# A change to a kernel

A Trainium2 kernel in raw Bass. Each change is traced through the code before it is run; then its result is given, and at the end why.

## The inputs

The reference program's inputs, by name, type and shape:

~~~text
x: float32 [32, 100, 256]
ctx_1024: float32 [32, 361, 256]
L0_xattn_Wq: float32 [256, 256]
L0_xattn_bq: float32 [256]
L0_xattn_Wk: float32 [256, 256]
L0_xattn_bk: float32 [256]
L0_xattn_Wv: float32 [256, 256]
L0_xattn_bv: float32 [256]
L0_xattn_gamma: float32 [256]
L0_xattn_beta: float32 [256]
L0_ffn_ln_g: float32 [256]
L0_ffn_ln_b: float32 [256]
L0_ffn_rW: float32 [256, 8]
L0_ffn_rb: float32 [8]
L0_ffn_W1: float32 [8, 256, 512]
L0_ffn_b1: float32 [8, 512]
L0_ffn_W2: float32 [8, 512, 256]
L0_ffn_b2: float32 [8, 256]
~~~

## The kernel

This version passes the check below. Parts that the changes do not touch are left out, as marked.

~~~python
import concourse.bass as bass
from concourse import mybir
from contextlib import ExitStack
FP32 = mybir.dt.float32
BF16 = mybir.dt.bfloat16
I32 = mybir.dt.int32
U32 = mybir.dt.uint32
ALU = mybir.AluOpType
ACT = mybir.ActivationFunctionType
AXIS = mybir.AxisListType
B, Q, D = 32, 100, 256
KEYS = 361
H, DH = 16, 16
E, HF = 8, 512
EPS = 1e-5
KT = 3
KPAD = KT * 128
LAST = KEYS - 2 * 128
PROD = [0, 0, 0, 1, 1, 2]
QPART = [0, 1, 2, 0, 1, 0]
ROWS = 16 * len(PROD)
MROWS = ROWS + 3
# ... lines 23 to 28 stand in the diff
class Batch:
    def __init__(self, turn, c):
        self.index = turn * 3 + c if c or isinstance(turn, int) else turn * 3
        self.slot = c % 3
        self.turn = turn + c // 3 if c // 3 else turn
        self.known = isinstance(turn, int)
    def valid(self):
        return not self.known or 0 <= self.index < B
class Tile:
    def __init__(self, turn, c):
        self.known = isinstance(turn, int)
        self.base, self.c = turn, c
        self.index = turn * 2 + c if c or self.known else turn * 2
        self.slot = c % 2
        self.turn = turn + c // 2 if c // 2 else turn
    def later(self, n):
        return Tile(self.base, self.c + n)
def after(eng, sem, value):
# ... lines 47 to 52 stand in the diff
    with eng.Fori(first, 10) as turn:
        for r in range(3):
            iteration(turn, r)
    for i in range(30, 35):
        iteration(0, i)
def build(nc, x, ctx_t, wq_t, bq, wk_t, bk, wv_t, bv, gamma, beta, ln_g, ln_b, rw, rb, w1, b1, w2, b2,
          ident_d, route_c, sum_c, kscr, qscr, zscr, zf_d, y_d, out):
    es = ExitStack()
    with es:
        def sem(name):
            return es.enter_context(nc.semaphore(name))
        def sb(stack, name, shape, dt=FP32):
            return stack.enter_context(nc.sbuf_tensor(name, shape, dt))
        def pb(stack, name, shape, dt=FP32):
            return stack.enter_context(nc.psum_tensor(name, shape, dt))
        x_all = sb(es, "x_all", [Q, B, D])
# ... lines 69 to 73 left out
        mean0 = sb(es, "mean0", [Q, B])
        rstd0 = sb(es, "rstd0", [Q, B])
        x_loaded = [sem(f"x_loaded{k}") for k in range(4)]
        const_loaded = sem("const_loaded")
        N_CONST = 13
        w1_loaded = sem("w1_loaded")
        x2_step = sem("x2_step")
# ... lines 81 to 85 left out
        att = ExitStack()
        with att:
            stats0 = sb(att, "stats0", [Q, B, 6])
            ln0 = [sb(att, f"ln0_{k}", [Q, B]) for k in range(4)]
            ct = sb(att, "ct", [128, 3, 2, KPAD])
            wq_s = sb(att, "wq_s", [128, 2, D])
            wk_s = sb(att, "wk_s", [128, 2, D])
            wv_s = sb(att, "wv_s", [128, 2, D])
            bq_s = sb(att, "bq_s", [128, 2])
            bk_s = sb(att, "bk_s", [128, 2])
            bv_s = sb(att, "bv_s", [128, D])
# ... lines 97 to 107 stand in the diff
            v_aug = sb(att, "v_aug", [128, 3, KT * H, 32])
            negmax = sb(att, "negmax", [Q, H])
            m_part = sb(att, "m_part", [H, 3, Q], BF16)
            m_rest = sb(att, "m_rest", [H, Q])
            p_t = sb(att, "p_t", [128, 4, 4 * Q])
            zt_s = sb(att, "zt_s", [128, G * Q])
            den = sb(att, "den", [Q, H])
            rden = sb(att, "rden", [Q, H])
            zn = sb(att, "zn", [Q, H, DH])
            z_in = sb(att, "z_in", [Q, 3, D])
# ... lines 118 to 123 stand in the diff
            rstd = sb(att, "rstd", [Q, 1])
            half = sb(att, "half", [Q, 1])
            zf_s = sb(att, "zf_s", [Q, 3, D])
            zft = sb(att, "zft", [128, 2 * Q])
            s_row = [pb(att, f"s_row{k}", [128, 512]) for k in range(2)]
            s_t = [pb(att, f"s_t{k}", [128, 512]) for k in range(2)]
            pj = [pb(att, f"pj{k}", [128, 512]) for k in range(2)]
            zt = pb(att, "zt", [128, 512])
            tr = pb(att, "tr", [128, 512])
            ctx_loaded = [sem(f"ctx_loaded{k}") for k in range(3)]
# ... lines 134 to 140 left out
            d_ready, dt_done, dt_copied = sem("d_ready"), sem("dt_done"), sem("dt_copied")
            q_done, k_done, v_done = sem("q_done"), sem("k_done"), sem("v_done")
            qh_ready, qm_ready, kh_ready, km_ready = sem("qh_ready"), sem("qm_ready"), sem("kh_ready"), sem("km_ready")
            q_rest_ready, q_low_ready = sem("q_rest_ready"), sem("q_low_ready")
            k_rest_ready, k_low_ready = sem("k_rest_ready"), sem("k_low_ready")
            v_biased, v_neg_ready, v_ready = sem("v_biased"), sem("v_neg_ready"), sem("v_ready")
            s_row_done, max_done = sem("s_row_done"), sem("max_done")
            mt_done, m_step = sem("mt_done"), sem("m_step")
            s_t_done, exp_done, p_ready, pv_done = sem("s_t_done"), sem("exp_done"), sem("p_ready"), sem("pv_done")
            zt_copied, zrow_done, z_step, tail_step = sem("zt_copied"), sem("zrow_done"), sem("z_step"), sem("tail_step")
            zf_stored = [sem(f"zf_stored{k}") for k in range(3)]
# ... lines 152 to 159 stand in the diff
            def _(sp):
                sp.dma_start(ident[:], ident_d).then_inc(const_loaded, 16)
                sp.dma_start(wq_s[:], wq_t).then_inc(const_loaded, 16)
                sp.dma_start(wk_s[:], wk_t).then_inc(const_loaded, 16)
                sp.dma_start(wv_s[:], wv_t).then_inc(const_loaded, 16)
                sp.dma_start(bq_s[:], bq).then_inc(const_loaded, 16)
                sp.dma_start(bk_s[:], bk).then_inc(const_loaded, 16)
                sp.dma_start(bv_s[:], bv.unsqueeze(0).broadcast_to([128, D])).then_inc(const_loaded, 16)
                for dst, src in zip(row_c, (gamma, beta, ln_g, ln_b)):
                    sp.dma_start(dst[:], src.unsqueeze(0).broadcast_to([Q, D])).then_inc(const_loaded, 16)
                sp.dma_start(rw_s[:], rw.rearrange("(c p) e -> p c e", p=128)).then_inc(const_loaded, 16)
                sp.dma_start(rb_s[:], rb.unsqueeze(0).broadcast_to([Q, E])).then_inc(const_loaded, 16)
                xv = x.rearrange("b q d -> q b d")
                for k in range(4):
                    sp.dma_start(x_all[:, 8 * k:8 * k + 8, :], xv[:, 8 * k:8 * k + 8, :]).then_inc(x_loaded[k], 16)
                def iteration(turn, i):
                    a, m, d, f = (Batch(turn, i + k) for k in (2, 1, -1, -3))
                    if f.valid():
# ... lines 178 to 250 stand in the diff
                def project(b, item):
                    if item == 0:
                        pe.wait_ge(d_ready, b.index + 1)
                        after(pe, v_biased, 2 * b.index - 1)
                        for c in range(2):
                            last = nc.tensor.transpose(pj[0][:, c * Q:c * Q + Q], drow[:, c * 128:c * 128 + 128], ident[0:Q, 0:Q])
                        last.then_inc(dt_done, 1)
# ... lines 258 to 265 left out
                    elif item < 4:
# ... lines 267 to 271 left out
                        for c in range(2):
                            last = nc.tensor.matmul(pj[t][:, 0:KEYS], wk_s[:, c, t * 128:t * 128 + 128],
                                                    ct[:, b.slot, c, 0:KEYS], start=(c == 0), stop=(c == 1))
                        last.then_inc(k_done, 1)
                    else:
                        n = item - 4
                        pe.wait_ge(k_rest_ready, 2 * b.index + 1 + n)
                        for kt in ((0, 1), (2,))[n]:
                            for c in range(2):
                                last = nc.tensor.matmul(pj[n][:, kt % 2 * D:kt % 2 * D + D], ct[:, b.slot, c, kt * 128:kt * 128 + 128],
                                                        wv_s[:, c, :], start=(c == 0), stop=(c == 1))
# ... lines 283 to 305 stand in the diff
                    if g == 0:
                        pe.wait_ge(v_ready, b.index + 1)
                        after(pe, zt_copied, b.index)
                    pe.wait_ge(p_ready, NG * b.index + g + 1)
                    kt, grp = g % KT, g // KT
                    n = LAST if kt == KT - 1 else 128
                    for j in range(4):
# ... lines 313 to 330 stand in the diff
                def router(f):
                    pe.wait_ge(zft_copied, f.index + 1)
                    for c in range(2):
# ... lines 334 to 360 stand in the diff
                def copy_parts(a, item):
                    if item == 0:
                        act.wait_ge(dt_done, a.index + 1)
                        after(act, q_done, a.index)
# ... lines 365 to 407 stand in the diff
                v = nc.vector
                dve.wait_ge(x_loaded[0], 16)
                dve.wait_ge(x_loaded[1], 16)
                dve.wait_ge(x_loaded[2], 16)
                dve.wait_ge(x_loaded[3], 16)
                dve.wait_ge(const_loaded, 16 * N_CONST)
                with dve.Fori(0, B) as b:
                    v.bn_stats(stats0[:, b, :], x_all[:, b, :]).then_inc(stats0_done, 1)
# ... lines 416 to 430 left out
                def rsqrt(step, out_, var, a, b_):
                    step(v.tensor_scalar(a.bitcast(I32), var.bitcast(I32), 1, None, ALU.logical_shift_right))
                    step(v.tensor_scalar(out_.bitcast(I32), a.bitcast(I32), -1.0, float(MAGIC), ALU.mult, ALU.add))
                    for _ in range(3):
                        step(v.tensor_tensor(a, out_, out_, ALU.mult))
                        step(v.tensor_tensor(a, a, var, ALU.mult))
# ... lines 437 to 481 stand in the diff
                        after(dve, mt_done, b.index)
                    v.tensor_reduce(negmax[:, h:h + 1], s_row[h % 2][0:Q, 0:KEYS], AXIS.X, ALU.max, negate=True).then_inc(max_done, 1)
                def max_parts(b):
                    n = M_STEPS * b.index
                    dve.wait_ge(mt_done, b.index + 1)
                    p = Batch(b.turn, b.slot - 1) if not b.known else Batch(0, b.index - 1)
                    if p.valid():
                        dve.wait_ge(m_stacked[p.slot], 48 * p.turn + 48)
                    v.tensor_copy(m_part[:, 0], tr[0:H, 0:Q]).then_inc(m_step, 1)
                    dve.wait_ge(m_step, n + 1)
                    v.tensor_tensor(m_rest[:], tr[0:H, 0:Q], m_part[:, 0], ALU.subtract).then_inc(m_step, 1)
                    dve.wait_ge(m_step, n + 2)
                    v.tensor_copy(m_part[:, 1], m_rest[:]).then_inc(m_step, 1)
                    dve.wait_ge(m_step, n + 3)
# ... lines 496 to 502 stand in the diff
                    dve.wait_ge(zrow_done, b.index + 1)
                    v.tensor_scalar(den[:], heads[:, :, DH], TINY, None, ALU.max).then_inc(z_step, 1)
                    dve.wait_ge(z_step, n + 1)
                    v.reciprocal(rden[:], den[:]).then_inc(z_step, 1)
                    dve.wait_ge(z_step, n + 2)
                    p = Batch(b.turn, b.slot - 1) if not b.known else Batch(0, b.index - 1)
                    if p.valid():
                        dve.wait_ge(z_stored[p.slot], 16 * p.turn + 16)
                    v.tensor_tensor(zn[:], heads[:, :, 0:DH], rden[:].unsqueeze(2).broadcast_to([Q, H, DH]),
                                    ALU.mult).then_inc(z_step, 1)
                def tail(b, part):
                    n = TAIL * b.index + TAIL_AT[part]
                    k = [n]
                    def step(ins):
                        k[0] += 1
                        ins.then_inc(tail_step, 1)
                        dve.wait_ge(tail_step, k[0])
                    def statistics(src):
                        step(v.bn_stats(st6[:], src))
# ... lines 522 to 576 stand in the diff
            w2_s = sb(ffn, "w2_s", [128, 4, E, D])
            b1_s = sb(ffn, "b1_s", [128, E, HF])
            b2_s = sb(ffn, "b2_s", [128, E, D])
            cst = sb(ffn, "cst", [Q, E + B + 128 + B])
# ... lines 581 to 686 left out
                def step(k):
                    more = not k.known or k.index + 1 < NT
                    e = expert(k.later(1)) if more else None
                    if not k.known or k.index + 2 < NT:
                        rows_transposed(k.later(2))
                    if more:
                        up(k.later(1), e)
                    hidden_transposed(k)
                    if not k.known or k.index >= 1:
                        down(k.later(-1))
# ... lines 697 to 715 left out
                def step(k):
                    if not k.known or k.index + 2 < NT:
                        up(k.later(2))
                    act.wait_ge(ht_done, k.index + 1)
                    after(act, down_done, k.index - 1)
                    nc.scalar.activation(hidt[:, k.slot], p_ht[k.slot][:], ACT.Copy).then_inc(ht_copied, 1)
                    if not k.known or k.index + 1 < NT:
                        gelu(k.later(1))
# ... lines 724 to 743 left out
                def step(k):
                    if not k.known or k.index + 4 < NT:
                        gather(k.later(4))
                    if k.known and k.index == 0:
                        return
                    k = k.later(-1)
                    pool.wait_ge(y_ready, k.index + 1 if k.known else scatters[k.slot])
                    pool.reg_add(scatters[1 - k.slot], scatters[k.slot], 1)
                    pool.indirect_dma_start(y_d, bass.IndirectOffsetOnAxis(idx_s[:, k.slot:k.slot + 1], 0), ys[:, k.slot, :], None,
                                            bounds_check=2 * B * Q - 1, oob_is_err=False).then_inc(scattered[k.slot], 16)
# ... lines 754 to 761 left out
                def step(ins):
                    n[0] += 1
                    ins.then_inc(route_step, 1)
                    dve.wait_ge(route_step, n[0])
# ... lines 766 to 882 left out
        with end:
# ... lines 884 to 897 left out
            def _(act):
                for m in range(PARTS):
                    act.wait_ge(sum_step, 2 * W * (m + 1))
                    act.dma_start(ov[:, m * W:m * W + W], x_all[:, m * W:m * W + W]).then_inc(out_stored, 16)
                act.wait_ge(out_stored, 16 * PARTS)
            @blk.vector
            def _(dve):
                for m in range(PARTS):
                    dve.wait_ge(y_loaded[m], 32)
                    for c in range(2):
                        for j in range(W):
# ... lines 909 to 928 stand in the diff
        "w1": p["ffn_W1"], "b1": p["ffn_b1"], "w2": p["ffn_W2"], "b2": p["ffn_b2"],
        "ident_d": np.eye(128, dtype=np.float32),
        "route_c": np.concatenate([np.tile(np.concatenate([np.arange(E, 0, -1), 128 * np.arange(B), np.arange(128)]), (Q, 1)),
                                   1 + np.arange(B) * Q + np.arange(Q)[:, None]], 1).astype(np.float32),
        "sum_c": np.concatenate([np.triu(np.ones((Q, Q)), 1), np.ones((Q, Q))], 1).astype(np.float32),
# ... lines 934 to 941 stand in the diff
    args["out"] = nc.dram_tensor("out_x", [B, Q, D], FP32, kind="ExternalOutput").ap()
    build(nc, **args)
    r = run_bass_kernel_spmd(nc, [{"in_" + k: np.ascontiguousarray(a) for k, a in arrays.items()}], core_ids=[0])
    return r.results[0]["out_x"]
~~~

## The check

Each version is built for the chip and then run in the instruction-level simulator with its race detector on. The run must end, and the outputs must be finite and agree with the reference within bounds. A version can fail by a data race, a semaphore race, a deadlock, NaN or inf, wrong values, a read of memory that it has not written, or a refusal by the build. The simulator fills memory that was never written with NaN and refuses most reads of bytes that still belong to an earlier tile.

## Change 1, to the kernel above

~~~diff
--- before.py
+++ after.py
@@ -23,6 +23,7 @@
 G = 4
 NG = G * KT
 TINY = 1e-30
+SCORES_LAG, GUARD_LAG, VALUES_LAG = 4, 5, 7
 MAGIC = 0x5F3759DF
 NT = (2 * B * Q + E * 127) // 128
 CH = 16
@@ -47,6 +48,10 @@
     if isinstance(value, int) and value <= 0:
         return
     eng.wait_ge(sem, value)
+def lagging(turn, i, s, lag):
+    return Batch(turn, i + (s - lag) // NG), (s - lag) % NG
+def computed(eng, value):
+    return value if isinstance(value, int) else eng.snap(value)
 def pipeline(eng, iteration, first=1):
     for i in range(-2, 3 * first):
         iteration(0, i)
@@ -97,11 +102,11 @@
             row_c = [sb(att, f"row_c{k}", [Q, D]) for k in range(4)]
             drow = sb(att, "drow", [Q, D])
             dt_s = sb(att, "dt_s", [128, 2, Q])
-            q_part = sb(att, "q_part", [128, 3, 2, Q], BF16)
+            q_part = sb(att, "q_part", [128, 2, 3, Q], BF16)
             q_rest = sb(att, "q_rest", [128, 2, Q])
-            k_part = sb(att, "k_part", [128, 3, 2, KEYS], BF16)
+            k_part = sb(att, "k_part", [128, 2, 3, KEYS], BF16)
             k_rest = sb(att, "k_rest", [128, 2, KEYS])
-            k_stack = sb(att, "k_stack", [128, 3, H, KPAD], BF16)
+            k_stack = sb(att, "k_stack", [128, 3, H, KEYS], BF16)
             q_stack = sb(att, "q_stack", [128, 3, H, Q], BF16)
             v_raw = sb(att, "v_raw", [128, KT * H, DH])
             v_neg = sb(att, "v_neg", [128, KT * H, DH])
@@ -118,6 +123,10 @@
             u = sb(att, "u", [Q, D])
             y = sb(att, "y", [Q, D])
             t1 = sb(att, "t1", [Q, D])
+            nb0 = sb(att, "nb0", [Q, B])
+            td = sb(att, "td", [Q, D])
+            xbeta = sb(att, "xbeta", [Q, D])
+            v_pos = sb(att, "v_pos", [128, KT * H, DH])
             st6 = sb(att, "st6", [Q, 6])
             mv = sb(att, "mv", [Q, 2])
             var = sb(att, "var", [Q, 1])
@@ -152,8 +161,12 @@
             norm_ready, rstd_ready, pool_step, zf_ready = sem("norm_ready"), sem("rstd_ready"), sem("pool_step"), sem("zf_ready")
             norm_ready_y, norm_ready_t = sem("norm_ready_y"), sem("norm_ready_t")
             POOL_STEPS = 3
+            nb0_ready, td_ready, xbeta_ready = sem("nb0_ready"), sem("td_ready"), sem("xbeta_ready")
             zft_done, zft_copied, logits_done, logits_ready = sem("zft_done"), sem("zft_copied"), sem("logits_done"), sem("logits_ready")
             M_STEPS = 4
+            ROW_SLOTS = [(2 * s, 2 * s + 1) for s in range(6)] + [(6 + s,) for s in range(6, 10)] + [(), ()]
+            PROJECT_SLOTS = (0, 1, 2, 3, 5, 7)
+            Q_LOADS, K_LOADS = 16 * 3, 16 * len(PROD)
             Z_STEPS = 3
             blk = att.enter_context(nc.Block())
             @blk.sync
@@ -178,73 +191,89 @@
                         sp.wait_ge(zf_ready, f.index + 1)
                         sp.dma_start(zf_d[f.index], zf_s[:, f.slot]).then_inc(zf_stored[f.slot], 16)
                     if a.valid():
-                        after(sp, s_t_done, NG * (a.index - 2))
+                        q_read, k_read, parts, scored, stored = (computed(sp, n) for n in (
+                            Q_LOADS * a.turn, K_LOADS * a.turn, a.index + 1, NG * (a.index - 2), 16 * a.turn + 16))
+                        after(sp, v_done, 2 * (a.index - 2))
                         sp.dma_start(ct[:, a.slot, :, 0:KEYS], ctx_t[a.index]).then_inc(ctx_loaded[a.slot], 16)
+                        after(sp, q_stacked[a.slot], q_read)
+                        sp.wait_ge(q_low_ready, parts)
+                        sp.dma_start(qscr[a.slot].rearrange("t s r h k -> (r h) t s k"), q_part[:]).then_inc(q_stored[a.slot], 16)
+                        after(sp, k_stacked[a.slot], k_read)
+                        sp.wait_ge(k_low_ready, parts)
+                        sp.dma_start(kscr[a.slot].rearrange("t s r h k -> (r h) t s k"), k_part[:]).then_inc(k_stored[a.slot], 16)
+                        after(sp, s_t_done, scored)
+                        sp.wait_ge(q_stored[a.slot], stored)
+                        row = 0
+                        for n in (3, 2, 1):
+                            dst = q_stack[16 * row:16 * (row + n), a.slot].rearrange("r (t h) k -> r t (h k)", t=2)
+                            sp.dma_start(dst, qscr[a.slot, :, 0:n].rearrange("t s r h k -> (s r) t (h k)")).then_inc(q_stacked[a.slot], 16)
+                            row += n
+                        sp.wait_ge(k_stored[a.slot], stored)
+                        for g, s in enumerate(PROD):
+                            dst = k_stack[16 * g:16 * g + 16, a.slot].rearrange("r (t h) k -> r t (h k)", t=2)
+                            sp.dma_start(dst, kscr[a.slot, :, s].rearrange("t r h k -> r t (h k)")).then_inc(k_stacked[a.slot], 16)
                     if d.valid():
                         sp.wait_ge(z_step, Z_STEPS * d.index + Z_STEPS)
                         sp.dma_start(zscr[d.slot].rearrange("h q w -> q h w"), zn[:]).then_inc(z_stored[d.slot], 16)
-                    if a.valid():
-                        sp.wait_ge(q_low_ready, a.index + 1)
+                    if m.valid():
+                        sp.wait_ge(m_step, M_STEPS * m.index + M_STEPS)
                         for s in range(3):
-                            sp.dma_start(qscr[a.slot, s], q_part[:, s]).then_inc(q_stored[a.slot], 16)
-                        sp.wait_ge(k_low_ready, a.index + 1)
-                        for s in range(3):
-                            sp.dma_start(kscr[a.slot, s], k_part[:, s]).then_inc(k_stored[a.slot], 16)
+                            sp.dma_start(q_stack[ROWS + s:ROWS + s + 1, m.slot], m_part[:, s]).then_inc(m_stacked[m.slot], 16)
                     if d.valid():
                         sp.wait_ge(z_stored[d.slot], 16 * d.turn + 16)
                         rows = zscr[d.slot].rearrange("h q w -> (h q w)").rearrange("(r n) -> r n", n=D)
                         sp.dma_start(z_in[:, d.slot], rows).then_inc(z_loaded[d.slot], 16)
-                    if a.valid():
-                        sp.wait_ge(q_stored[a.slot], 48 * a.turn + 48)
-                        for g, s in enumerate(QPART):
-                            src = qscr[a.slot, s].rearrange("(h d) t k -> d t h k", d=DH)
-                            dst = q_stack[16 * g:16 * g + 16, a.slot].rearrange("d (t h) k -> d t h k", t=2)
-                            sp.dma_start(dst, src).then_inc(q_stacked[a.slot], 16)
-                        sp.wait_ge(k_stored[a.slot], 48 * a.turn + 48)
-                        for g, s in enumerate(PROD):
-                            src = kscr[a.slot, s].rearrange("(h d) t k -> d t h k", d=DH)
-                            dst = k_stack[16 * g:16 * g + 16, a.slot, :, 0:KEYS].rearrange("d (t h) k -> d t h k", t=2)
-                            sp.dma_start(dst, src).then_inc(k_stacked[a.slot], 16)
-                    if m.valid():
-                        sp.wait_ge(m_step, M_STEPS * m.index + M_STEPS)
-                        for s in range(3):
-                            sp.dma_start(q_stack[ROWS + s:ROWS + s + 1, m.slot], m_part[:, s]).then_inc(m_stacked[m.slot], 16)
-                sp.wait_ge(memsets, 5)
+                sp.wait_ge(memsets, 4)
                 pipeline(sp, iteration)
                 for k in range(3):
                     sp.wait_ge(zf_stored[k], 16 * len(range(k, B, 3)))
             @blk.gpsimd
             def _(pool):
-                for n, (dst, fill) in enumerate(((ct[:, :, :, KEYS:KPAD], 0.0), (k_stack[:, :, :, KEYS:KPAD], 0.0),
-                                                 (k_stack[ROWS:128, :, :, 0:KEYS], 1.0), (v_aug[:, :, :, DH:32], 0.0),
+                for n, (dst, fill) in enumerate(((ct[:, :, :, KEYS:KPAD], 0.0), (k_stack[ROWS:128], 1.0), (v_aug[:, :, :, DH:32], 0.0),
                                                  (v_aug[:, :, :, DH:DH + 1], 1.0))):
                     nc.gpsimd.memset(dst, fill).then_inc(memsets, 1)
                     pool.wait_ge(memsets, n + 1)
                 nc.gpsimd.memset(half[:], -0.5).then_inc(memsets, 1)
-                pool.wait_ge(memsets, 6)
+                pool.wait_ge(memsets, 5)
                 for e in range(E):
                     pool.dma_start(w1_s[:, :, e, :], w1[e].rearrange("(c p) f -> p c f", p=128)).then_inc(w1_loaded, 16)
+                for k in range(4):
+                    pool.wait_ge(x_loaded[k], 16)
+                pool.wait_ge(const_loaded, 16 * N_CONST)
                 g = nc.gpsimd
                 def iteration(turn, i):
-                    e = Batch(turn, i - 2)
-                    if not e.valid():
-                        return
-                    n = POOL_STEPS * e.index
-                    for k in range(3):
+                    a, e = Batch(turn, i + 2), Batch(turn, i - 2)
+                    def inverse_deviation(k):
                         pool.wait_ge(norm_ready, 3 * e.index + k + 1)
                         g.tensor_tensor(rstd[:], var[:], half[:], ALU.pow).then_inc(rstd_ready, 1)
-                        if k == 0:
-                            pool.wait_ge(norm_ready_y, e.index + 1)
-                            g.tensor_tensor(y[:], y[:], row_c[0][:], ALU.mult).then_inc(pool_step, 1)
-                            pool.wait_ge(pool_step, n + 1)
-                            g.tensor_tensor(y[:], y[:], row_c[1][:], ALU.add).then_inc(pool_step, 1)
-                        elif k == 2:
-                            pool.wait_ge(norm_ready_t, e.index + 1)
-                            g.tensor_tensor(t1[:], t1[:], row_c[2][:], ALU.mult).then_inc(pool_step, 1)
-                            pool.wait_ge(pool_step, n + 3)
-                            after(pool, zft_done, e.index - 2)
-                            after(pool, zf_stored[e.slot], 16 * e.turn)
-                            g.tensor_tensor(zf_s[:, e.slot], t1[:], row_c[3][:], ALU.add).then_inc(zf_ready, 1)
+                    if e.valid():
+                        inverse_deviation(0)
+                        g.tensor_tensor(xbeta[:], x_all[:, e.index, :], row_c[1][:], ALU.add).then_inc(xbeta_ready, 1)
+                        pool.wait_ge(norm_ready_y, e.index + 1)
+                        g.tensor_tensor(y[:], y[:], row_c[0][:], ALU.mult).then_inc(pool_step, 1)
+                        pool.wait_ge(xbeta_ready, e.index + 1)
+                        pool.wait_ge(pool_step, POOL_STEPS * e.index + 1)
+                        g.tensor_tensor(y[:], y[:], xbeta[:], ALU.add).then_inc(pool_step, 1)
+                    if a.valid():
+                        pool.wait_ge(qm_ready, a.index + 1)
+                        g.tensor_tensor(q_part[:, :, 2], q_rest[:], q_part[:, :, 1], ALU.subtract).then_inc(q_low_ready, 1)
+                        pool.wait_ge(km_ready, a.index + 1)
+                        g.tensor_tensor(k_part[:, :, 2], k_rest[:], k_part[:, :, 1], ALU.subtract).then_inc(k_low_ready, 1)
+                    if e.valid():
+                        inverse_deviation(1)
+                    if e.valid():
+                        inverse_deviation(2)
+                        g.tensor_tensor(x_all[:, e.index, :], y[:], u[:], ALU.add).then_inc(x2_step, 1)
+                        pool.wait_ge(norm_ready_t, e.index + 1)
+                        g.tensor_tensor(t1[:], t1[:], row_c[2][:], ALU.mult).then_inc(pool_step, 1)
+                        pool.wait_ge(pool_step, POOL_STEPS * e.index + 3)
+                        after(pool, zft_done, e.index - 2)
+                        after(pool, zf_stored[e.slot], 16 * e.turn)
+                        g.tensor_tensor(zf_s[:, e.slot], t1[:], row_c[3][:], ALU.add).then_inc(zf_ready, 1)
+                    if a.valid():
+                        after(pool, pv_done, NG * (a.index - 2))
+                        pool.wait_ge(v_neg_ready, 2 * a.index + 2)
+                        g.tensor_tensor(v_aug[:, a.slot, :, 0:DH], v_pos[:], v_neg[:], ALU.add).then_inc(v_ready, 1)
                 pipeline(pool, iteration, first=2)
             @blk.tensor
             def _(pe):
@@ -283,23 +312,27 @@
                         last.then_inc(v_done, 1)
                 def score_rows(b, h):
                     if h == 0:
-                        pe.wait_ge(q_stacked[b.slot], 96 * b.turn + 96)
-                        pe.wait_ge(k_stacked[b.slot], 96 * b.turn + 96)
+                        pe.wait_ge(q_stacked[b.slot], Q_LOADS * b.turn + Q_LOADS)
+                        pe.wait_ge(k_stacked[b.slot], K_LOADS * b.turn + K_LOADS)
                     after(pe, max_done, H * b.index + h - 1)
                     nc.tensor.matmul(s_row[h % 2][0:Q, 0:KEYS], q_stack[0:ROWS, b.slot, h, :],
                                      k_stack[0:ROWS, b.slot, h, 0:KEYS], start=True, stop=True).then_inc(s_row_done, 1)
-                def max_transposed(b):
+                def max_transposed(b, d):
                     pe.wait_ge(max_done, H * b.index + H)
-                    after(pe, z_step, Z_STEPS * (b.index - 1))
-                    after(pe, logits_ready, b.index - 3)
+                    if d.valid():
+                        pe.wait_ge(z_step, Z_STEPS * (d.index + 1))
+                    else:
+                        after(pe, m_step, M_STEPS * b.index)
                     nc.tensor.transpose(tr[0:H, 0:Q], negmax[:], ident[0:Q, 0:Q]).then_inc(mt_done, 1)
                 def scores(b, g):
                     if g == 0:
                         pe.wait_ge(m_stacked[b.slot], 48 * b.turn + 48)
                     after(pe, exp_done, NG * b.index + g - 1)
+                    kt = g % KT
+                    n = LAST if kt == KT - 1 else 128
                     for j in range(4):
-                        h, kt = 4 * (g // KT) + j, g % KT
-                        last = nc.tensor.matmul(s_t[g % 2][:, j * Q:j * Q + Q], k_stack[0:MROWS, b.slot, h, kt * 128:kt * 128 + 128],
+                        h = 4 * (g // KT) + j
+                        last = nc.tensor.matmul(s_t[g % 2][0:n, j * Q:j * Q + Q], k_stack[0:MROWS, b.slot, h, kt * 128:kt * 128 + n],
                                                 q_stack[0:MROWS, b.slot, h, :], start=True, stop=True)
                     last.then_inc(s_t_done, 1)
                 def values(b, g):
@@ -313,18 +346,23 @@
                         last = nc.tensor.matmul(zt[32 * j:32 * j + 32, grp * Q:grp * Q + Q], v_aug[0:n, b.slot, kt * H + 4 * grp + j, :],
                                                 p_t[0:n, g % 4, j * Q:j * Q + Q], start=(kt == 0), stop=(kt == KT - 1))
                     last.then_inc(pv_done, 1)
-                def z_rows(b):
-                    pe.wait_ge(zt_copied, b.index + 1)
-                    if not (b.known and b.index == B - 1):
-                        pe.wait_ge(m_step, M_STEPS * (b.index + 1) + M_STEPS)
-                    after(pe, logits_ready, b.index - 2)
+                def z_rows(d, c, f):
+                    pe.wait_ge(zt_copied, d.index + 1)
+                    if f.valid():
+                        pe.wait_ge(logits_ready, f.index + 1)
+                    else:
+                        pe.wait_ge(m_step, M_STEPS * (c.index + 1))
                     for grp in range(G):
                         last = nc.tensor.transpose(tr[0:Q, grp * 128:grp * 128 + 128], zt_s[:, grp * Q:grp * Q + Q], ident[:])
                     last.then_inc(zrow_done, 1)
-                def zf_transposed(f, d):
+                def zf_transposed(f, c, d):
                     pe.wait_ge(zf_ready, f.index + 1)
-                    after(pe, z_step, Z_STEPS * (d.index + 1) if d.valid() else Z_STEPS * B)
-                    after(pe, logits_ready, f.index)
+                    if c.valid():
+                        pe.wait_ge(m_step, M_STEPS * (c.index + 1))
+                    else:
+                        after(pe, z_step, Z_STEPS * min(d.index, B))
+                        after(pe, logits_ready, f.index)
+                        pe.wait_ge(m_step, M_STEPS * B)
                     for c in range(2):
                         last = nc.tensor.transpose(tr[:, c * Q:c * Q + Q], zf_s[:, f.slot, c * 128:c * 128 + 128], ident[0:Q, 0:Q])
                     last.then_inc(zft_done, 1)
@@ -334,27 +372,31 @@
                         last = nc.tensor.matmul(tr[0:Q, 256:256 + E], zft[:, c * Q:c * Q + Q], rw_s[:, c, :], start=(c == 0), stop=(c == 1))
                     last.then_inc(logits_done, 1)
                 pe.wait_ge(const_loaded, 16 * N_CONST)
-                pe.wait_ge(memsets, 5)
+                pe.wait_ge(memsets, 4)
                 def iteration(turn, i):
                     a, b, c, d, f = (Batch(turn, i + k) for k in (2, 1, 0, -1, -3))
-                    for s in range(NG + 2):
-                        if c.valid() and s < NG:
-                            scores(c, s)
-                        if c.valid() and s >= 2:
-                            values(c, s - 2)
-                        if b.valid() and s < 8:
-                            score_rows(b, 2 * s)
-                            score_rows(b, 2 * s + 1)
-                        if a.valid() and s < 6:
-                            project(a, s)
-                        if d.valid() and s == 2:
-                            z_rows(d)
-                        if f.valid() and s == 5:
-                            zf_transposed(f, d)
-                        if f.valid() and s == 7:
+                    for s in range(NG):
+                        n, g = lagging(turn, i, s, SCORES_LAG)
+                        if n.valid():
+                            scores(n, g)
+                        heads = ROW_SLOTS[s] if b.valid() else ()
+                        if heads:
+                            score_rows(b, heads[0])
+                        if a.valid() and s in PROJECT_SLOTS:
+                            project(a, PROJECT_SLOTS.index(s))
+                        if d.valid() and s == 8:
+                            z_rows(d, c, f)
+                        if f.valid() and s == 4:
+                            zf_transposed(f, c, d)
+                        if f.valid() and s == 6:
                             router(f)
+                        n, g = lagging(turn, i, s, VALUES_LAG)
+                        if n.valid():
+                            values(n, g)
+                        if len(heads) > 1:
+                            score_rows(b, heads[1])
                         if b.valid() and s == 10:
-                            max_transposed(b)
+                            max_transposed(b, d)
                 pipeline(pe, iteration)
             @blk.scalar
             def _(act):
@@ -365,43 +407,53 @@
                         nc.scalar.activation(dt_s[:, :, :].rearrange("p c k -> p (c k)"), pj[0][:, 0:2 * Q], ACT.Copy).then_inc(dt_copied, 1)
                     elif item == 1:
                         act.wait_ge(q_done, a.index + 1)
-                        before = Batch(a.turn if not a.known else 0, 0)
                         for t in range(2):
-                            nc.scalar.activation(q_part[:, 0, t, :], pj[1][:, t * Q:t * Q + Q], ACT.Identity,
+                            nc.scalar.activation(q_part[:, t, 0, :], pj[1][:, t * Q:t * Q + Q], ACT.Identity,
                                                  bias=bq_s[:, t:t + 1]).then_inc(qh_ready, 1)
                     elif item < 4:
                         t = item - 2
                         act.wait_ge(k_done, 2 * a.index + 1 + t)
-                        nc.scalar.activation(k_part[:, 0, t, :], pj[t][:, 0:KEYS], ACT.Identity,
+                        nc.scalar.activation(k_part[:, t, 0, :], pj[t][:, 0:KEYS], ACT.Identity,
                                              bias=bk_s[:, t:t + 1]).then_inc(kh_ready, 1)
                     elif item == 4:
                         act.wait_ge(q_rest_ready, 2 * a.index + 2)
-                        nc.scalar.activation(q_part[:, 1], q_rest[:], ACT.Copy).then_inc(qm_ready, 1)
+                        nc.scalar.activation(q_part[:, :, 1], q_rest[:], ACT.Copy).then_inc(qm_ready, 1)
                     elif item == 5:
                         act.wait_ge(k_rest_ready, 2 * a.index + 2)
-                        nc.scalar.activation(k_part[:, 1], k_rest[:], ACT.Copy).then_inc(km_ready, 1)
+                        nc.scalar.activation(k_part[:, :, 1], k_rest[:], ACT.Copy).then_inc(km_ready, 1)
+                def normalised(b, dst, ready):
+                    nc.scalar.activation(dst[:], x_all[:, b.index, :], ACT.Identity, bias=nb0[:, bass.ds(b.index, 1)],
+                                         scale=rstd0[:, bass.ds(b.index, 1)]).then_inc(ready, 1)
                 def exponentials(b, g):
                     act.wait_ge(s_t_done, NG * b.index + g + 1)
                     after(act, pv_done, NG * b.index + g - 3)
-                    nc.scalar.activation(p_t[:, g % 4, :], s_t[g % 2][:, 0:4 * Q], ACT.Exp).then_inc(exp_done, 1)
+                    n = LAST if g % KT == KT - 1 else 128
+                    nc.scalar.activation(p_t[0:n, g % 4, :], s_t[g % 2][0:n, 0:4 * Q], ACT.Exp).then_inc(exp_done, 1)
                 act.wait_ge(const_loaded, 16 * N_CONST)
+                act.wait_ge(nb0_ready, 1)
                 def iteration(turn, i):
-                    a, p, c, d, f = (Batch(turn, i + k) for k in (2, 1, 0, -1, -3))
-                    if d.valid():
-                        act.wait_ge(pv_done, NG * d.index + NG)
-                        after(act, zrow_done, d.index)
-                        nc.scalar.activation(zt_s[:], zt[:, 0:G * Q], ACT.Copy).then_inc(zt_copied, 1)
+                    a, p, d, f = (Batch(turn, i + k) for k in (2, 1, -1, -3))
                     for s in range(NG):
-                        if c.valid():
-                            exponentials(c, s)
+                        if a.valid() and s == 0:
+                            normalised(a, drow, d_ready)
+                        n, g = lagging(turn, i, s, SCORES_LAG)
+                        if n.valid():
+                            exponentials(n, g)
+                        if d.valid() and s == 6:
+                            act.wait_ge(pv_done, NG * d.index + NG)
+                            after(act, zrow_done, d.index)
+                            nc.scalar.activation(zt_s[:], zt[:, 0:G * Q], ACT.Copy).then_inc(zt_copied, 1)
                         if f.valid() and s == 5:
                             act.wait_ge(zft_done, f.index + 1)
                             nc.scalar.activation(zft[:], tr[:, 0:2 * Q], ACT.Copy).then_inc(zft_copied, 1)
-                        if a.valid() and s < 6:
+                        if a.valid():
                             if s == 1 and p.valid():
-                                act.wait_ge(q_stored[p.slot], 48 * p.turn + 48)
-                                act.wait_ge(k_stored[p.slot], 48 * p.turn + 48)
-                            copy_parts(a, s)
+                                act.wait_ge(q_stored[p.slot], 16 * p.turn + 16)
+                                act.wait_ge(k_stored[p.slot], 16 * p.turn + 16)
+                            for item in {0: (0,), 1: (1,), 2: (2, 4), 3: (3,), 4: (5,)}.get(s, ()):
+                                copy_parts(a, item)
+                        if d.valid() and s == 8:
+                            normalised(d, td, td_ready)
                 pipeline(act, iteration)
             @blk.vector
             def _(dve):
@@ -437,45 +489,34 @@
                         step(v.tensor_scalar(b_, a, -0.5, 1.5, ALU.mult, ALU.add))
                         step(v.tensor_tensor(out_, out_, b_, ALU.mult))
                 rsqrt(step0, rstd0[:], ln0[0][:], ln0[1][:], ln0[2][:])
+                v.scalar_tensor_tensor(nb0[:], mean0[:], -1.0, rstd0[:], ALU.mult, ALU.mult).then_inc(nb0_ready, 1)
                 def projections(a, item):
-                    if item == 0:
-                        after(dve, dt_done, a.index)
-                        v.tensor_scalar(drow[:], x_all[:, a.index, :], mean0[:, bass.ds(a.index, 1)], rstd0[:, bass.ds(a.index, 1)],
-                                        ALU.subtract, ALU.mult).then_inc(d_ready, 1)
-                    elif item == 1:
+                    if item == 1:
                         for t in range(2):
                             dve.wait_ge(qh_ready, 2 * a.index + 2)
                             after(dve, q_low_ready, a.index)
-                            v.scalar_tensor_tensor(q_rest[:, t], pj[1][:, t * Q:t * Q + Q], bq_s[:, t:t + 1], q_part[:, 0, t, :],
+                            v.scalar_tensor_tensor(q_rest[:, t], pj[1][:, t * Q:t * Q + Q], bq_s[:, t:t + 1], q_part[:, t, 0, :],
                                                    ALU.add, ALU.subtract).then_inc(q_rest_ready, 1)
                     elif item < 4:
                         t = item - 2
                         dve.wait_ge(kh_ready, 2 * a.index + 1 + t)
                         after(dve, k_low_ready, a.index)
-                        v.scalar_tensor_tensor(k_rest[:, t], pj[t][:, 0:KEYS], bk_s[:, t:t + 1], k_part[:, 0, t, :],
+                        v.scalar_tensor_tensor(k_rest[:, t], pj[t][:, 0:KEYS], bk_s[:, t:t + 1], k_part[:, t, 0, :],
                                                ALU.add, ALU.subtract).then_inc(k_rest_ready, 1)
                     elif item == 4:
                         dve.wait_ge(v_done, 2 * a.index + 1)
-                        after(dve, v_ready, a.index)
                         bias2 = bv_s[:, :].unsqueeze(1).broadcast_to([128, 2, D])
                         v.tensor_tensor(v_raw[:, 0:2 * H, :].rearrange("p (t h) d -> p t (h d)", t=2), pj[0][:, :].rearrange("p (t n) -> p t n", t=2),
                                         bias2, ALU.add).then_inc(v_biased, 1)
-                        dve.wait_ge(qm_ready, a.index + 1)
-                        v.tensor_tensor(q_part[:, 2], q_rest[:], q_part[:, 1], ALU.subtract).then_inc(q_low_ready, 1)
                     elif item == 5:
                         dve.wait_ge(v_done, 2 * a.index + 2)
                         v.tensor_tensor(v_raw[:, 2 * H:3 * H, :].rearrange("p h d -> p (h d)"), pj[1][:, 0:D],
                                         bv_s[:, :], ALU.add).then_inc(v_biased, 1)
-                        dve.wait_ge(km_ready, a.index + 1)
-                        v.tensor_tensor(k_part[:, 2], k_rest[:], k_part[:, 1], ALU.subtract).then_inc(k_low_ready, 1)
                     elif item == 6:
                         dve.wait_ge(v_biased, 2 * a.index + 2)
+                        after(dve, v_ready, a.index)
                         v.tensor_scalar(v_neg[:], v_raw[:], 0.0, None, ALU.min).then_inc(v_neg_ready, 1)
-                    elif item == 7:
-                        dve.wait_ge(v_neg_ready, a.index + 1)
-                        after(dve, pv_done, NG * (a.index - 2))
-                        v.scalar_tensor_tensor(v_aug[:, a.slot, :, 0:DH], v_raw[:], 0.0, v_neg[:],
-                                               ALU.max, ALU.add).then_inc(v_ready, 1)
+                        v.tensor_scalar(v_pos[:], v_raw[:], 0.0, None, ALU.max).then_inc(v_neg_ready, 1)
                 def row_max(b, h):
                     dve.wait_ge(s_row_done, H * b.index + h + 1)
                     if h == 0:
@@ -496,7 +537,8 @@
                     v.tensor_tensor(m_part[:, 2], m_rest[:], m_part[:, 1], ALU.subtract).then_inc(m_step, 1)
                 def guard(b, g):
                     dve.wait_ge(exp_done, NG * b.index + g + 1)
-                    v.tensor_scalar(p_t[:, g % 4, :], p_t[:, g % 4, :], 0.0, None, ALU.max).then_inc(p_ready, 1)
+                    n = LAST if g % KT == KT - 1 else 128
+                    v.tensor_scalar(p_t[0:n, g % 4, :], p_t[0:n, g % 4, :], 0.0, None, ALU.max).then_inc(p_ready, 1)
                 def z_normalised(b):
                     heads = tr[0:Q, :].rearrange("q (h w) -> q h w", w=32)
                     n = Z_STEPS * b.index
@@ -522,55 +564,54 @@
                         v.tensor_copy(var[:], st6[:, 1:2])
                         step(v.bn_aggr(mv[:], st6[:]))
                         v.tensor_scalar(var[:], mv[:, 1:2], EPS, None, ALU.add).then_inc(norm_ready, 1)
-                    xb = x_all[:, b.index, :]
                     if part == 0:
-                        after(dve, zf_ready, b.index)
-                        step(v.tensor_scalar(t1[:], xb, mean0[:, bass.ds(b.index, 1)], rstd0[:, bass.ds(b.index, 1)],
-                                             ALU.subtract, ALU.mult))
+                        dve.wait_ge(td_ready, b.index + 1)
                         dve.wait_ge(z_loaded[b.slot], 16 * b.turn + 16)
-                        step(v.tensor_tensor(u[:], z_in[:, b.slot, :], t1[:], ALU.add))
+                        after(dve, x2_step, b.index)
+                        step(v.tensor_tensor(u[:], z_in[:, b.slot, :], td[:], ALU.add))
                         statistics(u[:])
                     elif part == 1:
                         dve.wait_ge(rstd_ready, 3 * b.index + 1)
                         v.tensor_scalar(y[:], u[:], mv[:, 0:1], rstd[:], ALU.subtract, ALU.mult).then_inc(norm_ready_y, 1)
                     elif part == 2:
                         dve.wait_ge(pool_step, POOL_STEPS * b.index + 2)
-                        step(v.tensor_tensor(y[:], y[:], xb, ALU.add))
                         statistics(y[:])
                     elif part == 3:
                         dve.wait_ge(rstd_ready, 3 * b.index + 2)
                         step(v.tensor_scalar(u[:], y[:], mv[:, 0:1], rstd[:], ALU.subtract, ALU.mult))
-                        v.tensor_tensor(xb, y[:], u[:], ALU.add).then_inc(x2_step, 1)
                         statistics(u[:])
                     elif part == 4:
                         dve.wait_ge(rstd_ready, 3 * b.index + 3)
+                        after(dve, zf_ready, b.index)
                         v.tensor_scalar(t1[:], u[:], mv[:, 0:1], rstd[:], ALU.subtract, ALU.mult).then_inc(norm_ready_t, 1)
-                    assert part == 4 or k[0] == TAIL * b.index + TAIL_AT[part + 1] if b.known else True
-                TAIL_AT = (0, 4, 4, 7, 10)
-                TAIL = 10
+                TAIL_AT = (0, 3, 3, 5, 8)
+                TAIL = 8
                 def add_logits(b):
                     dve.wait_ge(logits_done, b.index + 1)
                     v.tensor_tensor(logits[:, b.index, :], tr[0:Q, 256:256 + E], rb_s[:], ALU.add).then_inc(logits_ready, 1)
                 def iteration(turn, i):
-                    a, b, c, d, e, f = (Batch(turn, i + k) for k in (2, 1, 0, -1, -2, -3))
+                    a, b, d, e, f = (Batch(turn, i + k) for k in (2, 1, -1, -2, -3))
                     for s in range(NG):
-                        if a.valid() and s == 0:
-                            projections(a, 0)
-                        if c.valid():
-                            guard(c, s)
-                        if b.valid() and s < 8:
-                            row_max(b, 2 * s)
-                            row_max(b, 2 * s + 1)
-                        if a.valid() and 1 <= s < 8:
-                            projections(a, s)
+                        n, g = lagging(turn, i, s, GUARD_LAG)
+                        if n.valid():
+                            guard(n, g)
+                        heads = ROW_SLOTS[s] if b.valid() else ()
+                        if heads:
+                            row_max(b, heads[0])
+                        if a.valid():
+                            item = {1: 1, 2: 2, 3: 3, 6: 4, 8: 5, 9: 6}.get(s)
+                            if item:
+                                projections(a, item)
+                        if len(heads) > 1:
+                            row_max(b, heads[1])
+                        if e.valid() and s in TAIL_SLOTS:
+                            tail(e, TAIL_SLOTS.index(s))
+                        if f.valid() and s == 7:
+                            add_logits(f)
+                        if d.valid() and s == 9:
+                            z_normalised(d)
                         if b.valid() and s == 10:
                             max_parts(b)
-                        if d.valid() and s == 3:
-                            z_normalised(d)
-                        if e.valid() and s in TAIL_SLOTS:
-                            tail(e, TAIL_SLOTS.index(s))
-                        if f.valid() and s == 8:
-                            add_logits(f)
                 pipeline(dve, iteration)
         ffn = ExitStack()
         with ffn:
@@ -909,20 +950,21 @@
                             xb = x_all[:, m * W + j, :]
                             nc.vector.scalar_tensor_tensor(xb, y1[c][m][:, j, :], wt[:, c, m * W + j:m * W + j + 1], xb, ALU.mult, ALU.add).then_inc(sum_step, 1)
                         dve.wait_ge(sum_step, W * (2 * m + c + 1))
-TAIL_SLOTS = (0, 2, 5, 7, 9)
+TAIL_SLOTS = (1, 3, 6, 8, 10)
 def kernel(**inputs):
     import numpy as np
     import concourse.bacc as bacc
     from concourse.bass_utils import run_bass_kernel_spmd
     def lay(w):
         return np.ascontiguousarray(np.asarray(w).T.reshape(2, 128, D).transpose(1, 0, 2))
+    order = np.arange(D).reshape(2, 8, DH).transpose(0, 2, 1).reshape(-1)
     p = {k.replace("L0_", ""): np.asarray(v) for k, v in inputs.items()}
     ctx = p["ctx_1024"]
     arrays = {
         "x": p["x"],
         "ctx_t": np.ascontiguousarray(ctx.transpose(0, 2, 1).reshape(B, 2, 128, KEYS).transpose(0, 2, 1, 3)),
-        "wq_t": lay(p["xattn_Wq"]), "bq": p["xattn_bq"].reshape(2, 128).T,
-        "wk_t": lay(p["xattn_Wk"]), "bk": p["xattn_bk"].reshape(2, 128).T,
+        "wq_t": lay(p["xattn_Wq"][order]), "bq": p["xattn_bq"][order].reshape(2, 128).T,
+        "wk_t": lay(p["xattn_Wk"][order]), "bk": p["xattn_bk"][order].reshape(2, 128).T,
         "wv_t": lay(p["xattn_Wv"]), "bv": p["xattn_bv"],
         "gamma": p["xattn_gamma"], "beta": p["xattn_beta"],
         "ln_g": p["ffn_ln_g"], "ln_b": p["ffn_ln_b"], "rw": p["ffn_rW"], "rb": p["ffn_rb"],
@@ -934,8 +976,8 @@
     }
     nc = bacc.Bacc("TRN2", target_bir_lowering=False, num_devices=1)
     args = {k: nc.dram_tensor("in_" + k, a.shape, mybir.dt.from_np(a.dtype), kind="ExternalInput").ap() for k, a in arrays.items()}
-    args["kscr"] = nc.dram_tensor("kscr", [3, 3, 128, 2, KEYS], BF16, kind="Internal").ap()
-    args["qscr"] = nc.dram_tensor("qscr", [3, 3, 128, 2, Q], BF16, kind="Internal").ap()
+    args["kscr"] = nc.dram_tensor("kscr", [3, 2, 3, DH, 8, KEYS], BF16, kind="Internal").ap()
+    args["qscr"] = nc.dram_tensor("qscr", [3, 2, 3, DH, 8, Q], BF16, kind="Internal").ap()
     args["zscr"] = nc.dram_tensor("zscr", [3, H, Q, DH], FP32, kind="Internal").ap()
     args["zf_d"] = nc.dram_tensor("zf_d", [B, Q, D], FP32, kind="Internal").ap()
     args["y_d"] = nc.dram_tensor("y_d", [2 * B * Q, D], FP32, kind="Internal").ap()
~~~

### Trace

**Step 1. Hunks in order.**
- Lags 4, 5 and 7, `lagging`, and `computed` (snaps register expressions).
- `q_part`/`k_part` become [128, 2, 3, ·]. `k_stack` shrinks to KEYS columns. New SBUF: `nb0`, `td`, `xbeta`, `v_pos`. New semaphores: `nb0_ready`, `td_ready`, `xbeta_ready`. New tables: `ROW_SLOTS`, `PROJECT_SLOTS`, Q_LOADS 48, K_LOADS 96.
- SP: one store per operand, three q loads, six k loads, `ct` gated on `v_done`, waits on memsets 4.
- Pool: four memsets plus `half`. It takes low parts, `xbeta`, x2 and `v_aug`.
- PE: new slots, new guards on bank `tr`, partial rows on `s_t`.
- ACT: writes `drow` and `td`, and runs its items in new slots.
- DVE: loses those jobs. TAIL is 8, TAIL_SLOTS (1, 3, 6, 8, 10).
- Host: row `order`, scratch shapes [3, 2, 3, 16, 8, ·].

**Step 2. Is the head layout still right?** `order` puts old row t*128+h*16+r at new row t*128+r*8+h, for weights and biases. The store view `(r h) t s k` maps partition r*8+h to [t, s, r, h]; r stride 8K and h stride K merge. The load `(s r) t (h k)` puts r on partitions and t*8+h on heads. Loads n = 3, 2, 1 fill rows 0–47 with splits 0, 1, 2, rows 48–79 with 0, 1, and rows 80–95 with 0, which is `QPART`. In DRAM the t stride is three s strides, so t and s merge and the store is three-dimensional. V keeps its original order. The layout closes.

**Step 3. Do partial rows read unwritten bytes?** LAST = 361 - 256 = 105. The slice kt*128 to kt*128+n ends at 361, exactly `KEYS`. For kt = 2, scores write `s_t[0:105]`, exp and guard use 0:105, and values read `p_t[0:n]`. `k_stack[ROWS:128]` is memset to 1 over all columns. `ct` padding is still zeroed because V reads columns 256–383. Memsets 1–4 cover what SP and PE need; the fifth is `half`, used by Pool only after its wait for 5.

**Step 4. Lags and order.** At iteration i, scores run (i-1, 8..11) in s = 0..3 and (i, 0..7) after. Guards trail one slot, values three. exp(g) needs values(g-4), issued one slot earlier on PE. scores(g) needs exp(g-2). At the batch change PE s=6 issues values(i-1, 11), ACT s=6 copies `zt`, and values(i, 0) at s=7 waits `zt_copied` >= i. The `p_t` slot is g%4 with 12 groups, so it continues. Batch 31 ends at i=32; epilogue iterations reach 34. In the loop at turn 1, r=0, `Batch(turn, -1)` has index 2, slot 2, turn 0.

**Step 5. Bank `tr`.** max_transposed(i) comes at i-1, s=10. zf_transposed at s=4 waits `m_step` >= 4(i+1), so its readers are done. Router waits `zft_copied`. z_rows at s=8 waits `logits_ready` >= f+1, or for i = 1, 2 `m_step`. max_transposed at s=10 waits `z_step` >= 3(d+1). At i=32, `c` is invalid: `z_step` >= 93 covers batch 30, and `m_step` >= 128. At i=33, min(32, 32) gives 96. No reader shares the bank with a PE write.

**Step 6. Can the rearranged waits form a cycle?** SP at i needs `k_low_ready` for i+2. Pool needs km from ACT s=4, which needs k_rest from DVE s=3, kh from ACT s=3, and K from PE s=3. Pool's first e block needs `norm_ready` (DVE s=1) and `norm_ready_y` (DVE s=3). DVE s=1 needs `z_loaded[i-2]`, issued by SP at i-1, and `td_ready`, from ACT s=8 at i-1. DVE s=6 needs pool_step 3e+2, before Pool's low parts. DVE s=8 needs rstd 3e+2, after km. PE s=4 needs `m_stacked` for i, from SP at i-1 after DVE s=10 there. SP's `s_t_done` >= 12i comes from PE s=3. Every edge points backwards.

**Step 7. Slot reuse.** `ct` waits `v_done` >= 2(a-2), meaning batch a-3 finished both V items. Stack loads wait s_t_done 12(a-2), also covering a-3's row scores since matmuls complete in program order. Scratch stores wait for all earlier loads (48 and 96 per turn). ACT waits `q_stored`/`k_stored` of a-1 before rewriting parts; 16*turn+16 matches one store per slot turn. `v_aug` is rewritten after pv_done 12(a-2).

**Step 8. Tail counts and Pool.** Part 0: u, bn_stats, bn_aggr = 3; part 2: 2; part 3: 3. That gives (0, 3, 3, 5, 8), total 8. Pool steps: y mult is 1, y add 2, t1 mult 3, as waited. `v_neg_ready` rises by 2 per batch, and Pool waits 2a+2. `u` and `y` are rewritten only after x2_step >= b. `rstd` rewrites follow `norm_ready_y`, part 3's step, and `norm_ready_t`. `t1` is rewritten after zf_ready >= b. No Pool operand is in PSUM.

**Step 9. ACT's new tiles.** `nb0` = (-mean)*rstd, and ACT waits `nb0_ready`, which follows DVE's x loads and `rsqrt`. `drow` is rewritten after ACT's own `dt_done` wait. Is `td` overwritten while DVE reads it? The reader is DVE s=1; the write is ACT s=8. guard(i-1, 11) at DVE s=4 raises `p_ready`, PE's values raise `pv_done`, and ACT s=6 waits for it. At i=32 this still holds.

**Step 10. Removed waits.** Part 0 no longer waits `zf_ready`, yet it rewrites `u` and `mv`, which part 4 of the batch before reads. Item 4 no longer waits `v_ready` before rewriting `v_raw`, which `v_pos` read. In both cases reader and writer are DVE instructions. For most i the row-max chain also orders them: row_max at s=0 raises `max_done`, PE answers, DVE waits `s_row_done`. At i=32 and 33 that chain is gone and only queue order remains. The Trainium skill's PSUM page gives strict FIFO and its VectorE page reports stale data for read-after-write; here the earlier instruction reads and the later one writes, so the read comes first. Cross-engine readers of these bytes have their own waits.

**Step 11. Space.** New tiles add 1024+1024+3072+128 bytes and `k_stack` gives back 2208, about 3 KiB net. The printed attention tiles with `x_all` and `w1_s` come to about 188 KiB against roughly 208; some small tiles are left out.

**Step 12. Weighing.** No certain fault is found. The riskiest new access is part 0's write of `u` after part 4's read in the last iterations. Queue order closes it, beside `after(dve, x2_step, b.index)` for Pool's read. A detector stricter about same-engine reuse would report a race there. The second risk is the unseen PE waits in project items 1–3. The forecast is a pass.

Verdict before the run: it passes the check (chance of passing: 75 in 100).

### Result

The version failed with a data race.

~~~text
RaceCondition: Single-core race (core 0)
WRITE(u) without proper synchronization with prior op READ(u) which is DVE instruction #1931, but this WRITE is only synchronized with DVE instructions through #1929.
Prior Instruction I-4703 : DVE TensorScalarPtr wait:S[zf_ready]>=29 out=[dt.float32@t1_set:[[256, 100], [1, 256]]] in=[dt.float32@u_set:[[256, 100], [1, 256]], dt.float32@mv_set:[[2, 100], [1, 1]], dt.float32@rstd_set:[[1, 100], [1, 1]]] op0=AluOpType.subtract reverse0=False op1=AluOpType.mult reverse1=False apply_transpose=False is_tensor_scalar_addr=False is_scalar_tensor_tensor=False is_tensor_tensor_scan=False negate_second_output=False  update:S[norm_ready_t]++1
Current Instruction I-4713 : DVE TensorTensor wait:S[x2_step]>=30 out=[dt.float32@u_set:[[256, 100], [1, 256]]] in=[dt.float32@z_in_set:[[768, 100], [1, 256]], dt.float32@td_set:[[256, 100], [1, 256]]] op=AluOpType.add  update:S[tail_step]++1
~~~

## Why change 1 failed

Another version passed the same check. Against the failing version (the hunks that bear on the fault; 2 others are left out):

~~~diff
--- before.py
+++ after.py
@@ -568,6 +562,7 @@
                         dve.wait_ge(td_ready, b.index + 1)
                         dve.wait_ge(z_loaded[b.slot], 16 * b.turn + 16)
                         after(dve, x2_step, b.index)
+                        after(dve, norm_ready_t, b.index)
                         step(v.tensor_tensor(u[:], z_in[:, b.slot, :], td[:], ALU.add))
                         statistics(u[:])
                     elif part == 1:
~~~

Part 0 of `tail` writes `u` behind `after(dve, x2_step, b.index)`. Part 4 of the batch before reads `u` and signals only `norm_ready_t`.

The message pairs batch 29's part 4 (`zf_ready` >= 29) with batch 30's part 0 (`x2_step` >= 30). Pool raises `x2_step` before it waits for `norm_ready_t`, so 30 there does not cover that read. The old `after(dve, zf_ready, b.index)` in part 0 did, because Pool raises `zf_ready` after waiting for `norm_ready_t`. The change moved it to part 4.

Until then `max_parts`, issued after part 4 in slot 10, closed the gap by waiting on its own `m_step`. Its last call is batch 31 at i=30. Batch 29's part 4 runs at i=31 with nothing like it behind it. The "through #1929" is likely `zn` of batch 30 at slot 9, reached through `z_loaded`, with the guard and part 4 following.

The repair's `after(dve, norm_ready_t, b.index)` waits for 30, exactly batch 29's increment. It is a real ordering edge and a cure; it also covers `mv`.

The rule comes from the message: the checker wants a wait or an explicit drain even for read then write on one engine, here DVE. The Trainium skill's VectorE page reports stale data only for read-after-write, removed by one intervening instruction. This pair is a read before a write, and guards stand between the two instructions.

On a chip. Only the checker objects to this; by the code and the pages no harm to the result on a chip follows (not run).

The trace in hindsight. Step 10 found the exact pair: part 0 "rewrites `u` and `mv`, which part 4 of the batch before reads". It saw that the last iterations have only queue order, then closed the point with "the read comes first". That the checker accepts queue order was assumed. The first version hinted otherwise: its item 4 waited for `v_ready`, which DVE itself raised there, before rewriting `v_raw`. Step 12 even named a stricter detector, yet treated it as remote.

Step 10 also misplaced the protection. The row-max chain has already ended at i=31, since `Batch(turn, i + 1)` is 32. What orders part 0 at i=31 is `max_parts` of batch 31, issued after part 4 at i=30. Following that wait gives the first bad pair as batches 29 and 30. Step 8 accepted `x2_step` for rewriting `u`, which covers Pool's read and not part 4's.

The `v_raw` reuse raised beside it is not touched by the printed hunk. There the row-max chain does hold: whenever a next item 4 runs at slot 6, `Batch(turn, i + 1)` is valid, and `row_max` of head 2 at slot 1 waits for a matmul that waited for head 0's `max_done`, raised after item 6 of the iteration before.

To carry over. When a wait is moved from a tile's rewrite to a later instruction, list every reader it covered transitively, same-engine ones included, and test the pipeline's last iterations, where waits of other stages disappear. For this race detector, queue order on VectorE does not order a read before a later write.
